# A change to a kernel

A Trainium2 kernel in raw Bass. Each change is traced through the code before it is run; then its result is given, and at the end why.

## The inputs

The reference program's inputs, by name, type and shape:

~~~text
x: float32 [1024, 512]
src: int32 [17408]
dst: int32 [17408]
L0_gnn_W: float32 [512, 512]
L0_gnn_b: float32 [512]
L0_gnn_diffusion_weights: float32 [4]
L0_ffn_Wg: float32 [512, 64]
L0_ffn_bg: float32 [64]
L0_ffn_W1: float32 [64, 512, 256]
L0_ffn_b1: float32 [64, 256]
L0_ffn_W2: float32 [64, 256, 512]
L0_ffn_b2: float32 [64, 512]
L0_ffn_gamma: float32 [512]
L0_ffn_beta: float32 [512]
L1_gnn_W1: float32 [512, 1024]
L1_gnn_att_src1: float32 [8, 128]
L1_gnn_att_dst1: float32 [8, 128]
L1_gnn_b1: float32 [1024]
L1_gnn_W2: float32 [1024, 512]
L1_gnn_att_src2: float32 [8, 64]
L1_gnn_att_dst2: float32 [8, 64]
L1_gnn_b2: float32 [512]
L1_ffn_Wr: float32 [512, 8]
L1_ffn_br: float32 [8]
L1_ffn_W1: float32 [8, 512, 256]
L1_ffn_b1: float32 [8, 256]
L1_ffn_W2: float32 [8, 256, 512]
L1_ffn_b2: float32 [8, 512]
~~~

## The kernel

This version passes the check below. Parts that the changes do not touch are left out, as marked.

~~~python
from contextlib import ExitStack
import concourse.bass as bass
from concourse import mybir
ALU = mybir.AluOpType
ACT = mybir.ActivationFunctionType
F32 = mybir.dt.float32
F32R = mybir.dt.float32r
BF16 = mybir.dt.bfloat16
F16 = mybir.dt.float16
I32 = mybir.dt.int32
U32 = mybir.dt.uint32
X = mybir.AxisListType.X
RMAX = bass.bass_isa.ReduceOp.max
P = 128
KIB = 1024
# ... lines 16 to 18 left out
def build(nc, ins, out):
    x_d, src_d, dst_d = ins["x"], ins["src"], ins["dst"]
    N, D = x_d.shape
    E = src_d.shape[0]
    NT = N // P
    KD = D // P
# ... lines 25 to 29 left out
    HEADS, CH1 = ins["L1_gnn_att_src1"].shape
# ... lines 31 to 38 left out
    with ctx:
# ... lines 40 to 49 left out
        def place(name, shape, dt, at):
            return nc.alloc_sbuf_tensor_at(name, shape, dt, offset=BASE + at)
# ... lines 52 to 54 left out
        PS = ctx.enter_context(nc.psum_tensor("PS", [P, 8, 512], F32))
# ... lines 56 to 63 left out
        before = place("before", [P, P], BF16, 98 * KIB + 768)
# ... lines 65 to 78 left out
        xs_dram = [nc.dram_tensor(f"xs{n}_scratch", (N * k + P, D), F32, kind="Internal").ap() for n, k in ((0, TOPK), (1, 1))]
# ... lines 80 to 92 left out
        def layernorm(name, src, xln, xT, loaded=None, vectors=None):
# ... lines 94 to 96 left out
            with nc.Block() as block:
# ... lines 98 to 123 left out
                def _(act):
# ... lines 125 to 129 left out
                    for t in range(NT):
                        act.wait_ge(s_turned, t + 1)
                        act.copy(xT[:, :, t * P:(t + 1) * P],
# ... lines 133 to 168 left out
        rows = place("rows", [1, 6, NT], F32, 206 * KIB + 256)
        rowi = place("rowi", [1, 3, NT], I32, 206 * KIB + 512)
        both = place("both", [P, 2, N], F32, 176 * KIB)
# ... lines 172 to 184 left out
        s_xt, s_xtm, s_h0, s_hi0, s_lo0 = (sem("h0_" + k) for k in ("turned", "moved", "sum", "hi", "lo"))
# ... lines 186 to 200 left out
        def bank(n):
            return n if n < NT else n % 2
        class Vectors:
# ... lines 204 to 217 left out
            def load(self, sp):
# ... lines 219 to 226 left out
                for j, w in enumerate(("L1_gnn_W1", "L1_gnn_W1", "L1_gnn_W2", "L1_gnn_W2")):
# ... lines 228 to 244 left out
            def summed(self, pe, i):
                name, k, c = self.chunks[i]
                pe.wait_ge(self.s_wtm, i + 1)
                for b in range(4):
# ... lines 249 to 252 left out
                    else:
                        at = (KD + k) * 2 * HEADS
                        to = PS[:, 7, at:at + 2 * HEADS].rearrange("p (a h) -> p a h", a=2)[:, :, 2 * b:2 * b + 2]
# ... lines 256 to 265 left out
            def move_att(self, act):
                act.wait_ge(self.s_attp, 1)
                act.wait_ge(self.s_zero, 1)
                act.copy(self.att1T[:], PS[:, 4, 0:2 * HEADS])
                for a in range(2):
                    for half in range(2):
                        own = slice(half * CH2, (half + 1) * CH2)
                        last = act.copy(self.att2T[own, :, 2 * a + half], PS[own, 4, 2 * HEADS + a * HEADS // 2:
                                                                              2 * HEADS + (a + 1) * HEADS // 2])
                last.then_inc(self.s_attm, 1)
            def move(self, act, first, last):
                for i in range(first, last):
# ... lines 278 to 280 left out
                    act.copy(self.wct[:, i % 2, :], PS[:, 5 + i % 2, :]).then_inc(self.s_wtm, 1)
# ... lines 282 to 284 left out
                act.copy(v1[:].rearrange("p k n -> p (k n)"), PS[:, 7, 0:KD * 2 * HEADS])
                act.copy(v2[:].rearrange("p k n -> p (k n)"), PS[:, 7, KD * 2 * HEADS:(KD + KF) * 2 * HEADS])
        vectors = Vectors()
        with nc.Block() as block:
# ... lines 289 to 299 left out
            def _(pool):
# ... lines 301 to 321 left out
                def own_edge(t):
                    own = slice(t * P, (t + 1) * P)
# ... lines 324 to 329 left out
                for i in range(NT):
                    own = slice(i * P, (i + 1) * P)
# ... lines 332 to 343 left out
            def _(dve):
# ... lines 345 to 370 left out
                LO, HI, CNT, END, BEG, DEL = (rows[:, k, :] for k in range(6))
# ... lines 372 to 467 left out
            def _(act):
                def turned_x(t):
                    act.wait_ge(s_xt, t + 1)
                    act.copy(by_tile(xT, t), PS[:, 4, :].rearrange("p (k n) -> p k n", k=KD)).then_inc(s_xtm, 1)
                def turned_bank(t):
                    at = 4 if t == NT - 1 else 6
                    return PS[:, at:at + 2, :].rearrange("p a (i n) -> p (a i) n", n=P)
                def counts_moved(t):
                    act.copy(by_tile(CT, t), turned_bank(t)).then_inc(s_ctm, 1)
# ... lines 477 to 489 left out
                def higher(t):
                    act.wait_ge(s_h0, t + 1)
                    act.copy(hi_x[:, t, :], PS[:, 5, :]).then_inc(s_hi0, 1)
# ... lines 493 to 502 left out
                for t in range(NT):
                    act.wait_ge(s_tile, t + 1)
                    act.copy(C[:, t, :], PS[:, 2 * (t % 2):2 * (t % 2) + 2, :].rearrange("p a n -> p (a n)")
# ... lines 506 to 528 left out
                for i in range(1, STEPS + 1):
                    for t in range(NT):
# ... lines 531 to 534 left out
                        act.activation(cur[:, n % 4, :], PS[:, bank(n), :], ACT.Copy,
# ... lines 536 to 538 left out
                        if i < STEPS:
                            act.wait_ge(s_cur, n + 1)
                            act.copy(hi[(i + 1) % 2][:, t, :], cur[:, n % 4, :]).then_inc(s_hi, 1)
# ... lines 542 to 544 left out
            def _(pe):
                pe.wait_ge(s_const, 1)
                pe.wait_ge(s_eflt, 1)
                for a, e in enumerate((srcf, dstf)):
# ... lines 549 to 562 left out
                def turn_C(t):
# ... lines 564 to 569 left out
                    at = 4 if t == NT - 1 else 6
                    for i in range(NT):
                        mm = pe.transpose(PS[:, at + i // 4, (i % 4) * P:(i % 4 + 1) * P], C[:, t, i * P:(i + 1) * P],
# ... lines 573 to 614 left out
                def term(n, j, first, last):
# ... lines 616 to 618 left out
                    pe.matmul(PS[:, bank(n), :], adj[:, j, t * P:(t + 1) * P], high, start=first, stop=False)
                    return pe.matmul(PS[:, bank(n), :], adj[:, j, t * P:(t + 1) * P], low, start=False, stop=last)
# ... lines 621 to 639 left out
        def routing(name, X0, K, logits_w, bias_d, b2_d, flat, NB, xs, xln, xT, sb, prefetch, vectors=None):
            s_w, s_log, s_logm, s_exp, s_pick = (sem(f"{name}_{k}") for k in ("w", "logits", "moved", "exp", "pick"))
# ... lines 642 to 656 left out
            with nc.Block() as block:
# ... lines 658 to 701 left out
                def _(act):
# ... lines 703 to 712 left out
                    act.copy(swT[:], PS[0:X0, 0:2, :].rearrange("p a n -> p (a n)")).then_inc(s_twm, 1)
                @block.vector
                def _(dve):
# ... lines 716 to 797 left out
                    rows = cnt if flat else more
                    link(dve.tensor_scalar(nb[:], rows[:], float(P - 1), None, ALU.add))
# ... lines 800 to 834 left out
        def router_buffers(tag, X0, K, NB, flat, at, scratch=None):
# ... lines 836 to 849 left out
            for group in (names, passing):
                if group is passing:
                    made["end"] = at
                    at = at if scratch is None else scratch[0]
                for k, (shape, dt) in group.items():
                    if k == "c0" and scratch is not None:
                        at = scratch[1]
# ... lines 857 to 859 left out
                    made[k] = place(f"{tag}_{k}", shape, dt, at)
                    if k == "M":
                        made["M_at"] = at
                    at += (size + 31) // 32 * 32
            if scratch is None:
                made["end"] = at
# ... lines 866 to 900 left out
        def first_row(eng, table, n, rows):
            return eng.value_load(table[0:1, n:n + 1] if isinstance(n, int) else table[0:1, bass.ds(n, 1)],
                                  min_val=0, max_val=rows)
        def wait(eng, s, v):
            if not isinstance(v, int) or v > 0:
                eng.wait_ge(s, v)
# ... lines 907 to 915 left out
        def experts(tag, blocks, table, W1_d, W2_d, b1_d, xs, ys, rows, loop, s_w, fetched, owner=None, picked=None,
# ... lines 917 to 921 left out
            s_t, s_tm, s_h, s_hm, s_y, s_ym = (sem(tag + "_" + k) for k in ("t", "tm", "h", "hm", "y", "ym"))
            s_b1, s_b1t, s_b1m, s_beta = (sem(tag + "_" + k) for k in ("b1", "b1t", "b1m", "beta"))
            def expert(eng, e):
                if owner is not None and e >= NX:
                    return bass.ds(first_row(eng, owner, e - NX, NX - 1), 1)
                return slice(e, e + 1) if isinstance(e, int) else bass.ds(e, 1)
            with nc.Block() as block:
                @block.gpsimd
                def _(pool):
# ... lines 931 to 934 left out
                    def fetch(e):
                        wait(pool, s_t, e - 3)
                        pool.indirect_dma_start(xg[:, e % 4, :], None, xs[0:rows, :], bass.IndirectOffsetOnAxis(
                            picked[:, e:e + 1], 0), bounds_check=rows - 1, oob_is_err=False).then_inc(s_xg[e % 4], 16)
                    def store(e):
                        pool.wait_ge(s_ym, e + 1)
                        pool.indirect_dma_start(ys[0:rows, :], bass.IndirectOffsetOnAxis(picked[:, e:e + 1], 0),
                                                yo[:, e % 4, :], None, bounds_check=rows - 1, oob_is_err=False
# ... lines 943 to 956 left out
                def _(sp):
# ... lines 958 to 960 left out
                    def body(e, g, j, last):
                        wait(sp, s_y, e - 3)
                        if picked is None:
                            sp.dma_start(xg[:, j % 4, :], xs[bass.ds(first_row(sp, table, e, rows), P), :]
# ... lines 965 to 977 left out
                def _(pe):
# ... lines 979 to 983 left out
                    def turn(e, g, j):
                        pe.wait_ge(s_xg[j % 4], (g * (WR // 4) + j // 4 + 1) * 16)
                        wait(pe, s_tm, e - 1)
# ... lines 987 to 989 left out
                    def hidden(e, g, j):
                        pe.wait_ge(s_w[j], (g + 1) * 32)
                        pe.wait_ge(s_tm, e + 1)
                        wait(pe, s_hm, e - 1)
# ... lines 994 to 997 left out
                        mm.then_inc(s_h, 1)
                    def output(e, j):
                        pe.wait_ge(s_hm, e + 1)
                        wait(pe, s_ym, e - 1)
# ... lines 1002 to 1015 left out
                def _(act):
                    act.wait_ge(s_b1t, 1)
                    act.copy(b1T[:, :, 0:NX], PS[:, 6, 0:HC * NX].rearrange("p (c e) -> p c e", c=HC)).then_inc(s_b1m, 1)
                    act.wait_ge(s_b1m, 1)
                    def body(e, g, j, last):
                        col = expert(act, e)
                        act.wait_ge(s_h, e + 1)
                        wait(act, s_y, e - 1)
# ... lines 1024 to 1026 left out
                        a.then_inc(s_hm, 1)
                        if picked is None and not (isinstance(e, int) and e == 0):
                            store(e - 1, (j + 3) % 4)
                    def store(e, j):
                        e = e if isinstance(e, int) else within(act.snap(e), 0, blocks - 1)
                        row = first_row(act, table, e, rows)
                        act.wait_ge(s_ym, e + 1)
                        wait(act, s_ys[0], 16 * (e + 1))
# ... lines 1035 to 1042 left out
                def _(dve):
                    def turned(e, j):
                        dve.wait_ge(s_t, e + 1)
                        wait(dve, s_h, e - 1)
                        dve.tensor_copy(xgT[:, j % 2, :, :].rearrange("p k n -> p (k n)"), PS[:, j % 2, :]
                                        ).then_inc(s_tm, 1)
                    def moved(e, fours, j):
                        dve.wait_ge(s_y, e + 1)
                        if picked is None:
                            wait(dve, s_ys[0], 16 * (e - 2))
                        else:
                            wait(dve, s_ys[j], 16 * fours)
                        dve.tensor_copy(yo[:, j, :], PS[:, 4 + j % 2, :]).then_inc(s_ym, 1)
                    turned(0, 0)
                    def body(e, g, j, last):
                        if not last:
                            turned(e + 1, (j + 1) % 4)
                        if not (isinstance(e, int) and e == 0):
                            moved(e - 1, g * (WR // 4) + (j - 1) // 4, (j + 3) % 4)
                    loop(dve, body)
                    moved(blocks - 1, (blocks - 1) // 4, (blocks - 1) % 4)
# ... lines 1064 to 1069 left out
        s_t, s_tm, s_h, s_hm, s_y, s_ym = (sem("x1_" + k) for k in ("t", "tm", "h", "hm", "y", "ym"))
        with nc.Block() as block:
# ... lines 1072 to 1094 left out
            def _(pe):
                def body(j):
# ... lines 1097 to 1106 left out
                    mm.then_inc(s_h, 1)
                    pe.wait_ge(s_hm, j + 1)
# ... lines 1109 to 1114 left out
            def _(act):
                def body(j):
                    e = act.value_load(owni[0:1, bass.ds(j, 1)], min_val=0, max_val=NX0 - 1)
                    act.wait_ge(s_h, j + 1)
# ... lines 1119 to 1121 left out
                    a.then_inc(s_hm, 1)
# ... lines 1123 to 1151 left out
        s_free, s_xln, s_xt, s_xtm = (sem("c0_" + k) for k in ("free", "xln", "turned", "moved"))
        s_ab, s_h, s_hq, s_hm, s_hqm = (sem("c0_" + k) for k in ("ab", "h", "hq", "hm", "hqm"))
        with nc.Block() as block:
# ... lines 1155 to 1172 left out
            def _(pe):
# ... lines 1174 to 1180 left out
                for t in range(NT):
# ... lines 1182 to 1190 left out
                    own = slice(t * P, (t + 1) * P)
# ... lines 1192 to 1199 left out
                    if t >= 2:
                        pe.wait_ge(s_hm, t - 1)
# ... lines 1202 to 1205 left out
                    mm.then_inc(s_h, 1)
                    q = slice(t % 2 * FH1 // 2, (t % 2 + 1) * FH1 // 2)
# ... lines 1208 to 1212 left out
            def _(act):
                def h_moved(t):
                    act.wait_ge(s_h, t + 1)
                    act.copy(h1[:, t, 0:HEADS // 2, 0:CH1],
                             PS[:, 4 + t % 2, :].rearrange("p (h c) -> p h c", c=CH1)).then_inc(s_hm, 1)
                    act.wait_ge(s_hq, t + 1)
                    q = slice(t % 2 * FH1 // 2, (t % 2 + 1) * FH1 // 2)
                    act.copy(h1[:, t, HEADS // 2:HEADS // 2 + 2, 0:CH1],
                             PS[:, 6, q].rearrange("p (h c) -> p h c", c=CH1)).then_inc(s_hqm, 1)
# ... lines 1222 to 1225 left out
                for t in range(NT):
# ... lines 1227 to 1233 left out
                    if t:
                        h_moved(t - 1)
                    act.wait_ge(s_xt, t + 1)
                    act.copy(by_tile(xT, t), PS[:, 3, :].rearrange("p (k n) -> p k n", k=KD)).then_inc(s_xtm, 1)
# ... lines 1238 to 1286 left out
                    if t + 1 < NT:
                        summed(t + 1)
                    scaled(t)
                dve.wait_ge(s_ab, NT)
                dve.tensor_copy(ab[:].rearrange("p t h -> p (t h)"), PS[:, 7, 0:NT * 2 * HEADS])
        x2T = place("x2T", [P, KF, N], F32, 16 * KIB)
        as02 = place("as02", [P, NT, HEADS], F32, 97 * KIB + 256)
        b1T2 = place("b1T2", [P, HEADS], F32, 97 * KIB + 512)
        dn = place("dn", [P, 12], F32, 97 * KIB + 544)
        rd = place("rd", [P, 12], F32, 97 * KIB + 608)
        spare = place("spare", [P, HEADS], F32, 97 * KIB + 672)
        mrow = place("mrow", [P, 2, NT], F32, 97 * KIB + 704)
        zx = place("zx", [P, NT], F32, 97 * KIB + 768)
        zy = place("zy", [P, NT], F32, 97 * KIB + 864)
        q4 = place("q4", [P, 2, NT], F32, 97 * KIB + 800)
# ... lines 1302 to 1307 stand in the diff
        A3 = 64 + 2 * HEADS
        masked = place("masked", [P, N], F32, 106 * KIB)
        am = place("am", [P, RING, N], F32, 145 * KIB)
        PT = place("PT", [P, PR, N], F32, 161 * KIB)
        adb = place("adb", [P, 2, N], F32, 185 * KIB)
        qb = place("qb", [P, 2, N], F32, 193 * KIB)
        o1 = place("o1", [P, 9, CH1], F32, 201 * KIB)
        def wide(first_bank):
            return PS[:, first_bank:first_bank + 2, :].rearrange("p a n -> p (a n)")
        a2p = place("a2p", [P, 2, NT * 2 * HEADS], F32, 205 * KIB + 512)
        ab2 = place("ab2", [P, NT * 2 * HEADS], F32, 206 * KIB + 512)
        s_w2 = [lasting(f"W2t{j}") for j in range(2)]
        F2 = HEADS * CH2
        small_at = [193 * KIB + 512]
        def small(name, shape, dt):
# ... lines 1323 to 1327 left out
        class Tail:
# ... lines 1329 to 1378 left out
            def __init__(self, zo, bias, s_max, s_h, s_exp, s_O, s_ev, s_oT, s_all):
                self.zo, self.bias = zo, bias
                self.s_max, self.s_h, self.s_exp, self.s_O, self.s_ev, self.s_oT, self.s_all = (
                    s_max, s_h, s_exp, s_O, s_ev, s_oT, s_all)
# ... lines 1383 to 1401 left out
            def expert(self, eng, e):
                if e < NX1:
                    return slice(e, e + 1)
# ... lines 1405 to 1412 left out
            def load_w1(self, sp, half):
                own = slice(half * NX1 // 2, (half + 1) * NX1 // 2)
                sp.dma_start(self.w1x[:, own, :, :].rearrange("p o k h -> p (o k) h"),
                             ins["L1_ffn_W1"][own].rearrange("o (k p) h -> p (o k) h", p=P)).then_inc(self.s_w1[half], 16)
            def load_w2(self, sp, half):
                own = slice(half * NX1 // 2, (half + 1) * NX1 // 2)
                sp.dma_start(self.w2x[:, own, :, :].rearrange("p o k h -> p (o k) h"),
                             ins["L1_ffn_W2"][own].rearrange("o (k p) h -> p (o k) h", p=P)).then_inc(self.s_w2[half], 16)
            def load_early(self, sp, units):
                sp.wait_ge(self.s_max, NT * HEADS)
                sp.dma_start(self.b1sx[:], ins["L1_ffn_b1"]).then_inc(self.s_b1, 16)
                sp.wait_ge(self.s_h, units)
                self.load_w1(sp, 0)
            def load_late(self, sp):
# ... lines 1427 to 1429 left out
                rows = xs_dram[1][0:N, :].rearrange("(t p) d -> p t d", p=P)
                sp.wait_ge(self.s_xp, 6)
                sp.dma_start(rows[:, :, 0:self.DONE], x[:, :, 0:self.DONE]).then_inc(self.s_table, 16)
# ... lines 1433 to 1435 left out
                sp.dma_start(rows[:, :, self.DONE:], x[:, :, self.DONE:]).then_inc(self.s_table, 16)
# ... lines 1437 to 1484 left out
            def act_end(self, act):
                act.activation(warm[:], ident[:, 0:1], ACT.Sqrt)
                for half in range(2):
                    act.wait_ge(self.s_xt, 7 + half)
                    act.copy(self.xcT[:, half * 512:(half + 1) * 512], PS[:, 4 + half, :]).then_inc(self.s_xtm, 1)
# ... lines 1490 to 1522 left out
            def turn_x(self, pe, c, tiles, bank, first=0):
                for t in tiles:
                    mm = pe.transpose(PS[:, bank, (t - first) * P:(t - first + 1) * P], x[:, t, c * P:(c + 1) * P], ident[:])
                mm.then_inc(self.s_xt, 1)
            def sum_x(self, pe, c, tiles):
                for t in tiles:
# ... lines 1529 to 1642 left out
            def taken(self, dve, tiles, columns, heads):
                dve.wait_ge(self.s_ev, heads)
                dve.tensor_tensor(x[:, tiles, columns], x[:, tiles, columns], self.zo[:, tiles, columns], ALU.add
# ... lines 1646 to 1659 left out
            def dve_pair(self, dve, hd, s):
                A, B, C = slice(0, 2 * P), slice(2 * P, 3 * P), slice(3 * P, 3 * P + CH2)
                if hd == 6 and s < 4:
# ... lines 1663 to 1665 left out
                    self.taken(dve, slice(2 * s, 2 * s + 2), A, 4)
# ... lines 1667 to 1672 left out
                if (hd, s) in ((6, 5), (6, 6)):
                    self.taken(dve, slice(4 * (s - 5), 4 * (s - 5) + 4), B, 6)
# ... lines 1675 to 1686 left out
                if hd == 7 and s == 5:
                    self.taken(dve, slice(0, NT), C, 7)
            def dve_end(self, dve):
                def link(ins_):
                    self.link(dve, ins_)
                def rows(v, n=NX1):
                    return v[:].unsqueeze(2).to_broadcast([P, NT, n])
                def all_rows(v, n=NX1):
                    return v[:].unsqueeze(1).to_broadcast([P, NT, n])
                last = slice(3 * P, 4 * P)
                self.taken(dve, slice(0, NT), slice(3 * P + CH2, 4 * P), 8)
# ... lines 1698 to 1713 left out
                link(dve.tensor_tensor(self.lgx[:], PS[:, 7, 0:NT * NX1].rearrange("p (t e) -> p t e", e=NX1), rows(self.rx),
# ... lines 1715 to 1718 left out
                link(dve.tensor_tensor(self.wx[:], self.lgx[:], rows(self.mx), ALU.is_equal))
                link(dve.tensor_tensor(self.wx[:], self.wx[:], all_rows(self.rev), ALU.mult))
                link(dve.tensor_reduce(self.rk[:], self.wx[:], X, ALU.max))
                dve.tensor_tensor(self.Mb[:], all_rows(self.rev), rows(self.rk), ALU.is_equal).then_inc(self.s_pick, 1)
                link(dve.tensor_tensor(self.M[:], all_rows(self.rev), rows(self.rk), ALU.is_equal))
                dve.scalar_tensor_tensor(self.d0[:], self.mvx[:, :, 0], -1.0, self.rx[:], ALU.mult, ALU.mult)
                dve.tensor_tensor(self.rhs[:, :, 0, :], self.M[:], rows(self.tok), ALU.mult)
                link(dve.tensor_tensor(self.rhs[:, :, 2, :], self.M[:], rows(self.rx), ALU.mult))
                dve.tensor_tensor(self.rhs[:, :, 1, :], self.M[:], rows(self.d0), ALU.mult).then_inc(self.s_rhs, 1)
# ... lines 1728 to 1756 left out
                def moved(e, of):
# ... lines 1758 to 1791 left out
                def places():
# ... lines 1793 to 1797 left out
                    link(dve.tensor_tensor(self.Mc[:], self.jx[:, :, 0:1].rearrange("p j o -> p (j o)").unsqueeze(1
                                           ).to_broadcast([P, NT, MORE]), rows(self.col, MORE), ALU.is_equal))
                    link(dve.tensor_scalar(self.lof[:], self.hif[:], 0.0, None, ALU.is_equal))
                    link(dve.tensor_tensor(self.Mf[:], self.M[:], rows(self.lof), ALU.mult))
                    for n, v in ((0, self.tok), (1, self.d0), (2, self.rx)):
                        dve.tensor_tensor(self.rhs2[:, :, W + n * MORE:W + (n + 1) * MORE], self.Mc[:], rows(v, MORE),
# ... lines 1804 to 1809 left out
                    for v, a, b in ((self.nL, 0, 3), (self.gx, 1, 4)):
                        dve.tensor_tensor(self.rhs2[:, :, a * NX1:(a + 1) * NX1], self.Mf[:], rows(v), ALU.mult)
                        i = dve.tensor_tensor(self.rhs2[:, :, W + b * MORE:W + (b + 1) * MORE], self.Mc[:], rows(v, MORE),
# ... lines 1813 to 1821 left out
                for e in range(NB1):
# ... lines 1823 to 1829 left out
                    if e:
                        moved(e - 1, ofs[e - 1])
# ... lines 1832 to 1852 left out
                dve.wait_ge(self.s_restm, 1)
                dve.wait_ge(self.s_st[n % 4], 16 * (n // 4))
                dve.scalar_tensor_tensor(self.yo4[:, n % 4, :], PS[:, 4 + n % 2, :], self.sc[:, 3, n:n + 1],
                                         self.xg8[:, n % self.G8, :], ALU.mult, ALU.add).then_inc(self.s_last, 1)
            def biased_end(self, dve):
                i = dve.tensor_tensor(self.wx[:, :, 0], self.zmax[:, :, 0], self.zmax[:, :, 1], ALU.max)
                self.link(dve, i)
                self.link(dve, dve.tensor_tensor(self.wx[:, :, 0], self.wx[:, :, 0], self.zmax[:, :, 2], ALU.max))
                dve.tensor_tensor(self.g0[:], self.mx[:], self.mx[:], ALU.subtract)
                dve.tensor_scalar(nmt[:], self.wx[:, :, 0], -1.0, None, ALU.mult).then_inc(self.s_z, 1)
        def attend(tag, KI, CH, xT, W, h, bias_d, adr, qdr, final):
            F = HEADS * CH
            FH = F // 2
            PER = min(512 // (CH + 1), 4)
            NBK = -(-NT // PER)
# ... lines 1868 to 1895 stand in the diff
                if not final:
                    if hd < HEADS - 2:
# ... lines 1898 to 1905 stand in the diff
            def maxima(hd, s):
                if hd == 0:
                    return FIRST[s]
                if s == NT - 1:
                    return ((hd + 3, 0),) if hd + 3 < HEADS else ()
                return tuple((hd + 2, t) for t in LATER.get(s, ())) if hd + 2 < HEADS else ()
            A_ROW = {0: 2, **{8 * (hd - 3) + 6: hd for hd in range(3, HEADS)}}
            Q_AFTER = {1: 1, **{NT * (hd - 1): hd for hd in range(2, HEADS)}}
            def h_before(hd, s):
                return H0 + sum(at < (hd, s) for at in H_AFTER)
            if final:
                bias = place(tag + "_bias", [P, F], F32, 205 * KIB + 512)
                zo = place(tag + "_zo", [P, NT, F], F32, 129 * KIB)
                oT = place(tag + "_oT", [CH + 1, N], F32, 201 * KIB)
            s_ad, s_qb = [sem(f"{tag}_ad{j}") for j in range(2)], [sem(f"{tag}_qb{j}") for j in range(2)]
            s_q0, s_q0m = sem(tag + "_q0"), sem(tag + "_q0_moved")
# ... lines 1922 to 1925 left out
            s_a, s_am, s_row, s_b, s_bm, s_h, s_hm, s_ones, s_as, s_max, s_q, s_qc, s_qrow = (
                sem(f"{tag}_{k}") for k in ("a", "am", "row", "b", "bm", "h", "hm", "ones", "as", "max", "q", "qc",
                                            "qrow"))
            s_bias, s_relu, s_sum, s_all, s_exp, s_O, s_ev, s_tr, s_xm, s_chain = (
                sem(f"{tag}_{k}") for k in ("bias", "relu", "sum", "scores", "exp", "O", "ev", "tr", "xm", "chain"))
# ... lines 1931 to 1934 left out
            tail = Tail(zo, bias, s_max, s_h, s_exp, s_O, s_ev, s_oT, s_all) if final else None
            with nc.Block() as block:
                @block.sync
                def _(sp):
                    if not final:
                        with nc.allow_non_contiguous_dma(reason="one value per head and partition"):
                            sp.dma_start(b1T2[:], bias_d.rearrange("(h c) -> c h", c=CH)).then_inc(s_bias, 16)
                    else:
                        tail.load_first(sp, bias_d)
                    sp.wait_ge(s_am, 1)
                    sp.dma_start(adr, aTs[:]).then_inc(s_row, 16)
                    sp.wait_ge(s_row, 16)
                    for hd in range(HEADS):
                        if hd >= 2:
                            sp.wait_ge(s_exp, NT * (hd - 1))
                        sp.dma_start(adb[:, hd % 2, :], bcast(adr[HEADS + hd], N)).then_inc(s_ad[hd % 2], 16)
                        if hd:
                            sp.wait_ge(s_q, hd + 1)
                            with nc.allow_non_contiguous_dma(reason="one value per tile and partition"):
                                sp.dma_start(qdr[hd].rearrange("(t p) -> p t", p=P), q4[:, hd % 2, :]
                                             ).then_inc(s_qrow, 16)
                            sp.wait_ge(s_qrow, 16 * hd)
                            sp.dma_start(qb[:, hd % 2, :], bcast(qdr[hd], N)).then_inc(s_qb[hd % 2], 16)
                        if not final and hd == 4:
# ... lines 1959 to 1965 stand in the diff
                    if final:
                        tail.load_late(sp)
                @block.gpsimd
                def _(pool):
                    def link(ins, n, s=s_qc):
                        ins.then_inc(s, 1)
                        pool.wait_ge(s, n)
                    def q(hd):
                        pool.wait_ge(s_max, NT * hd + NT)
                        a_dst = ab[:, :, HEADS + hd:HEADS + hd + 1].rearrange("p t o -> p (t o)")
                        link(pool.tensor_tensor(zx[:], mrow[:, hd % 2, :], a_dst, ALU.add), 4 * hd + 1)
                        link(pool.tensor_scalar(zy[:], zx[:], 0.0, SLOPE - 1, ALU.max, ALU.mult), 4 * hd + 2)
                        link(pool.tensor_tensor(zx[:], zx[:], zy[:], ALU.add), 4 * hd + 3)
                        link(pool.tensor_tensor(zx[:], a_dst, zx[:], ALU.subtract), 4 * hd + 4)
                        wait(pool, s_qrow, 16 * (hd - 2))
                        pool.tensor_scalar(q4[:, hd % 2, :], zx[:], 1 / (SLOPE - 1), None, ALU.mult).then_inc(s_q, 1)
                    pool.memset(h[:, :, :, CH:CH + 1], 1.0).then_inc(s_ones, 1)
# ... lines 1983 to 1987 left out
                    for at in (0, 32, 64):
                        own = slice(at, at + 2 * HEADS)
# ... lines 1990 to 2005 left out
                    for k in range(PAIRS):
                        hd, s = k // NT, k % NT
                        if k == 0:
                            pool.wait_ge(s_q0m, 1)
                        elif s == 0:
                            pool.wait_ge(s_qb[hd % 2], 16 * (hd // 2 + hd % 2))
                        wait(pool, s_exp, k - RING + 1)
                        pool.tensor_tensor(am[:, k % RING, :], CT[:, s, :], qb[:, hd % 2, :], ALU.add
# ... lines 2014 to 2026 left out
                def _(act):
                    def relu(k):
# ... lines 2029 to 2031 left out
                        wait(act, s_all, k)
                        act.activation(RELU, adb[:, hd % 2, :], ACT.Relu, bias=ab[:, s, hd:hd + 1]
                                       ).then_inc(s_relu, 1)
                    def exp(k):
                        hd, s = k // NT, k % NT
                        act.wait_ge(s_all, k + 1)
                        wait(act, s_O, k - PR + 1)
                        act.activation(PT[:, k % PR, :], am[:, k % RING, :], ACT.Exp, bias=as02[:, s, hd:hd + 1],
                                       scale=1 - NEG_SLOPE).then_inc(s_exp, 1)
                    def moved(hd):
                        wait(act, s_tr, hd)
                        for half in range(2):
                            act.wait_ge(s_half if half == 0 else s_O, hd + 1 if half == 0 else NT * hd + NT)
                            act.copy(oT[:, half * 512:(half + 1) * 512], PS[0:CH + 1, half, :]).then_inc(s_oT, 1)
                    def next_moved(hd):
                        act.wait_ge(s_a2, hd + 1)
                        wait(act, s_a2s, hd - 1)
                        act.copy(a2p[:, hd % 2, :], PS[:, 3, 0:NT * 2 * HEADS]).then_inc(s_a2m, 1)
                    def out(hd, half):
                        act.wait_ge(s_tr, 2 * hd + half + 1)
                        act.activation(x2T[:, hd, half * 512:(half + 1) * 512], PS[:, turned_bank(hd, half), :], ACT.Relu,
                                       bias=b1T2[:, hd:hd + 1]).then_inc(s_xm, 1)
                    def h_moved(i, bank):
                        act.wait_ge(s_h, i + 1)
                        t, half, columns_in, _ = UNITS[i][0]
                        tiles, heads = len(UNITS[i]), (columns_in.stop - columns_in.start) // CH
                        first = half * HEADS // 2 + columns_in.start // CH if half < 2 else HEADS - 2
                        act.copy(h[:, t:t + tiles, first:first + heads, 0:CH],
                                 PS[:, bank, 0:tiles * heads * CH].rearrange("p (t h c) -> p t h c", h=heads, c=CH)
                                 ).then_inc(s_hm, 1)
                    act.wait_ge(s_a, 1)
                    act.copy(aTs[:], PS[0:2 * HEADS, 4:6, :].rearrange("p a n -> p (a n)")).then_inc(s_am, 1)
                    act.wait_ge(s_am, 1)
                    act.wait_ge(s_sel, 1)
                    act.copy(a3[0:2 * HEADS, :], aTs[:]).then_inc(s_high, 1)
                    h_moved(0, unit_bank(0))
                    act.wait_ge(s_rest, 1)
                    act.copy(mid[:], rest[:]).then_inc(s_mid, 1)
                    h_moved(1, unit_bank(1))
                    act.wait_ge(s_mid, 1)
                    act.copy(a3[32:32 + 2 * HEADS, :], mid[:])
                    act.wait_ge(s_last, 1)
                    act.copy(a3[64:64 + 2 * HEADS, :], rest[:]).then_inc(s_a3, 1)
                    act.activation(warm[:], ident[:, 0:1], ACT.Exp)
# ... lines 2076 to 2086 stand in the diff
                    for k in range(PAIRS):
                        hd, s = k // NT, k % NT
                        if k + 1 < PAIRS:
                            relu(k + 1)
                        exp(k)
# ... lines 2092 to 2098 stand in the diff
                            out(hd - 1, 0)
                        if not final and s == 1 and hd >= 2:
                            out(hd - 2, 1)
                        if not final and s == 3 and hd >= 2:
                            next_moved(hd - 2)
                    if not final:
                        out(HEADS - 2, 1)
                        out(HEADS - 1, 0)
                        out(HEADS - 1, 1)
                    else:
                        moved(HEADS - 1)
                        tail.act_end(act)
                @block.vector
                def _(dve):
                    def link(ins, n, s=s_chain):
                        ins.then_inc(s, 1)
                        dve.wait_ge(s, n)
                    def maxed(hd, t):
                        if t == 0:
                            dve.wait_ge(s_as, hd + 1)
                            wait(dve, s_q, hd - 1)
                        wait(dve, s_max, NT * hd + t)
                        dve.memset(spare[:, t:t + 1], 0.0)
                        dve.tensor_tensor_reduce(masked[:], wide(row_bank(hd)), mask[:, t, :], 1.0, -3.0e38, ALU.subtract, ALU.max,
                                                 mrow[:, hd % 2, t:t + 1]).then_inc(s_max, 1)
                    def counted(k):
                        dve.wait_ge(s_sum, k + 1)
                        dve.wait_ge(s_relu, k + 1)
                        dve.tensor_tensor(am[:, k % RING, :], RELU, am[:, k % RING, :], ALU.add).then_inc(s_all, 1)
                    def normed(hd):
                        if final:
                            dve.wait_ge(s_tr, hd + 1)
                        else:
                            dve.wait_ge(s_O, NT * hd + NT)
                        bank = 2 if final else 0
                        O = PS[:, bank:bank + NBK, 0:PER * (CH + 1)].rearrange("p b (t c) -> p b t c", c=CH + 1)
                        link(dve.tensor_scalar(dn[:, 0:NBK * PER].rearrange("p (b t) -> p b t", t=PER), O[:, :, :, CH],
                                               1e-16, None, ALU.add), 2 * hd + 1)
                        link(dve.reciprocal(rd[:, 0:NBK * PER], dn[:, 0:NBK * PER]), 2 * hd + 2)
                        scale = rd[:, 0:NBK * PER].rearrange("p (b t) -> p b t", t=PER).unsqueeze(3).to_broadcast(
                            [P, NBK, PER, CH])
                        if final:
                            dst = zo[:, :, hd * CH:(hd + 1) * CH]
                        else:
                            wait(dve, s_tr, 2 * hd)
                            dst = o1[:, 0:NBK * PER, :]
                        dst = dst.rearrange("p (b t) c -> p b t c", t=PER)
                        if final:
                            dve.tensor_tensor(dst, O[:, :, :, 0:CH], scale, ALU.mult).then_inc(s_ev, 1)
                        else:
                            for b in range(NBK):
                                dve.tensor_tensor(dst[:, b, :, :], O[:, b, :, 0:CH], scale[:, b, :, :], ALU.mult
                                                  ).then_inc(s_ev, 1)
                    dve.sem_inc(s_bm, 1)
# ... lines 2153 to 2175 left out
                def _(pe):
# ... lines 2177 to 2180 left out
                    def a_row(hd):
                        wait(pe, s_max, NT * (hd if hd > 2 else hd - 1))
                        if hd >= 2:
# ... lines 2184 to 2187 left out
                            mm.then_inc(s_as, 1)
# ... lines 2189 to 2192 left out
                        mm.then_inc(s_as, 1)
                    def h_tile(i, bank):
                        for tile, half, columns_in, columns_out in UNITS[i]:
                            for k in range(KI):
                                mm = pe.matmul(PS[:, bank, columns_out], xT[:, k, tile * P:(tile + 1) * P],
                                               W[half][:, k, columns_in], start=(k == 0), stop=(k == KI - 1))
                        mm.then_inc(s_h, 1)
                    def h_ready(hd, s):
                        wait(pe, s_hm, h_units(hd, s))
                    def gather(hd, s):
                        h_ready(hd, s)
                        pe.wait_ge(s_exp, NT * hd + s + 1)
                        for d in range(NT):
                            if s == 0 and d % PER == 0:
                                wait(pe, s_ev, NBK * (hd - 1) + d // PER + 1)
                            mm = pe.matmul(PS[:, d // PER, (d % PER) * (CH + 1):(d % PER + 1) * (CH + 1)],
                                           PT[:, (NT * hd + s) % PR, d * P:(d + 1) * P], h[:, s, hd, :],
                                           start=(s == 0 and d % PER == 0),
                                           stop=(s == NT - 1 and d in (NT - 1, *range(PER - 1, NT, PER))))
                        mm.then_inc(s_O, 1)
                    def columns(hd, s):
                        h_ready(hd, s)
                        pe.wait_ge(s_exp, NT * hd + s + 1)
                        for half in range(2):
                            if s == 0:
                                wait(pe, s_oT, 2 * hd - 1 + half)
                            mm = pe.matmul(PS[0:CH + 1, half, :], h[:, s, hd, :],
                                           PT[:, (NT * hd + s) % PR, half * 512:(half + 1) * 512], start=(s == 0),
                                           stop=(s == NT - 1))
# ... lines 2222 to 2231 stand in the diff
                        mm.then_inc(s_tr, 1)
                    def turned(hd, half, moved):
                        pe.wait_ge(s_ev, EVS * (hd + 1))
                        if hd < HEADS - 1:
                            wait(pe, s_xm, 2 * hd + half)
                            wait(pe, s_a2m, hd)
                        pe.wait_ge(s_hm, moved)
                        for d in range(NT // 2):
                            mm = pe.transpose(PS[:, turned_bank(hd, half), d * P:(d + 1) * P], o1[:, half * NT // 2 + d, :], ident[:])
                        mm.then_inc(s_tr, 1)
                    def next_scores(hd, bank, first=True, last=True):
                        pe.wait_ge(s_xm, 2 * hd + 2)
                        for t in range(NT):
                            mm = pe.matmul(PS[:, bank, t * 2 * HEADS:(t + 1) * 2 * HEADS], x2T[:, hd, t * P:(t + 1) * P],
                                           v2[:, hd, :], start=first and (last or t == 0),
                                           stop=last and (first or t == NT - 1))
# ... lines 2248 to 2258 left out
                    for i in range(H0):
                        wait(pe, s_hm, i - 1)
                        h_tile(i, unit_bank(i))
                        if i == 0:
                            pe.wait_ge(s_bm, 1)
                            a_row(1)
                        if i == (H0 - 4 if final else 1):
                            q_row(0)
                    pe.wait_ge(s_hm, H0)
                    pe.wait_ge(s_ones, 1)
                    pe.wait_ge(s_max, 2 * NT)
                    turns = 0
                    for k in range(PAIRS):
                        hd, s = k // NT, k % NT
                        if k in A_ROW:
# ... lines 2274 to 2289 stand in the diff
                            next_scores(hd - 2, 3)
                        if not final and s in (4, 7) and hd:
# ... lines 2292 to 2298 stand in the diff
                        turned(HEADS - 1, 1, len(UNITS))
                        next_scores(HEADS - 2, 4, True, False)
                        next_scores(HEADS - 1, 4, False, True)
        W2t = [place(f"W2t{j}", [P, KF, HEADS * CH2 // 2], F32, 177 * KIB) for j in range(2)]
        phase()
        attend("a1", KD, CH1, xT, W1t, h1, ins["L1_gnn_b1"], a_dram[0], q_dram[0], False)
        h2 = place("h2", [P, NT, HEADS, CH2 + 1], F32, 112 * KIB)
        phase()
        attend("a2", KF, CH2, x2T, W2t, h2, ins["L1_gnn_b2"], a_dram[1], q_dram[1], True)
_NAMES = ["x", "src", "dst", "L0_gnn_W", "L0_gnn_b", "L0_gnn_diffusion_weights", "L0_ffn_Wg", "L0_ffn_bg",
          "L0_ffn_W1", "L0_ffn_b1", "L0_ffn_W2", "L0_ffn_b2", "L0_ffn_gamma", "L0_ffn_beta", "L1_gnn_W1",
          "L1_gnn_att_src1", "L1_gnn_att_dst1", "L1_gnn_b1", "L1_gnn_W2", "L1_gnn_att_src2", "L1_gnn_att_dst2",
          "L1_gnn_b2", "L1_ffn_Wr", "L1_ffn_br", "L1_ffn_W1", "L1_ffn_b1", "L1_ffn_W2", "L1_ffn_b2"]
def kernel(**inputs):
# ... lines 2313 to 2325 left out
~~~

## The check

Each version is built for the chip and then run in the instruction-level simulator with its race detector on. The run must end, and the outputs must be finite and agree with the reference within bounds. A version can fail by a data race, a semaphore race, a deadlock, NaN or inf, wrong values, a read of memory that it has not written, or a refusal by the build. The simulator fills memory that was never written with NaN and refuses most reads of bytes that still belong to an earlier tile.

## Change 1, to the kernel above

~~~diff
--- before.py
+++ after.py
@@ -1302,6 +1302,7 @@
         RING = 4
         PR = 4
         aTs = place("aTs", [2 * HEADS, N], F32, 102 * KIB)
+        rl = place("rl", [P, N], F32, 102 * KIB)
         a3 = place("a3", [P, N], BF16, 110 * KIB)
         sel = place("sel", [P, 2 * HEADS], BF16, 97 * KIB + 896)
         warm = place("warm", [P, 1], F32, 97 * KIB + 928)
@@ -1868,28 +1869,36 @@
             SLOPE = 1 / NEG_SLOPE
             PAIRS = HEADS * NT
             EVS = 1 if final else NBK
-            RELU = wide(4)
+            RELU = rl[:] if final else wide(4)
             SECOND = 2 if final else 1
             def turned_bank(hd, half):
                 return 3 if hd < HEADS - 1 else 6 + half
             def row_bank(hd):
                 return SECOND if hd == 1 else 6
             def unit_bank(i):
-                return i % 2 if final else (0, 3, 0)[i]
+                if final:
+                    return i % 2 if i < H0 else 4 + i % 2
+                return (0, 3, 0)[i] if i < H0 else 3
             FQ = FH // 2
             quarters = [[(t + n, 1, slice(q * FQ, (q + 1) * FQ), slice(n * FQ, (n + 1) * FQ)) for n in range(2)]
                         for q in range(2) for t in range(0, NT, 2)]
+            UP_FRONT = 6
             if final:
-                UNITS = [[(t, 0, slice(0, FH), slice(0, FH))] for t in range(NT)] + quarters
-                H0 = 6
-                H_AT = (0, 1), (0, 3), (1, 1), (1, 5), (2, 1), (2, 5), (3, 5), (4, 1), (4, 5), (5, 1)
+                UNITS = [[(t, 0, slice(0, FH), slice(0, FH))] for t in range(UP_FRONT)]
+                for half, tiles in ((0, range(UP_FRONT, NT)), (1, range(NT))):
+                    UNITS += [[(t, half, slice(q * FQ, (q + 1) * FQ), slice(0, FQ))] for q in range(2) for t in tiles]
+                H0 = UP_FRONT
+                FIRST_HALF = UP_FRONT + 2 * (NT - UP_FRONT)
+                H_AT = ((0, 1), (0, 2), (0, 3), (0, 4),
+                        (1, 1), (1, 4), (1, 6), (2, 1), (2, 4), (2, 6), (3, 0), (3, 3),
+                        (3, 5), (3, 7), (4, 1), (4, 4), (4, 6), (5, 1), (5, 4), (5, 6))
             else:
                 UNITS = [[(NT - 1, 0, slice(0, FH), slice(0, FH))], [(NT - 1, 1, slice(0, FQ), slice(0, FQ))],
                          *([(t, 2, slice(0, FQ), out) for t, _, _, out in unit] for unit in quarters[NT // 2:])]
                 H0 = 3
                 H_AT = (0, 1), (0, 5), (1, 1)
             H_AFTER = dict(zip(H_AT, range(H0, len(UNITS))))
-            LATE = 3 if final else 2
+            LATE = 2
             H_MOVED = {(hd + (s + LATE) // NT, (s + LATE) % NT): i for (hd, s), i in H_AFTER.items()}
             assert H0 + len(H_AT) == len(UNITS)
             def h_units(hd, s):
@@ -1898,8 +1907,8 @@
                         return 2 if s == NT - 1 else 0
                     return 2 + s // 2 + 1
                 if hd < HEADS // 2:
-                    return s + 1
-                return NT + (hd - HEADS // 2) // 2 * (NT // 2) + s // 2 + 1
+                    return s + 1 if s < UP_FRONT else UP_FRONT + hd // 2 * (NT - UP_FRONT) + s - UP_FRONT + 1
+                return FIRST_HALF + (hd - HEADS // 2) // 2 * NT + s + 1
             FIRST = {**{s: ((2, s),) for s in range(5)}, 5: ((2, 5), (2, 6)), 6: ((2, 7),), 7: ((3, 0),)}
             LATER = ({0: (1,), 1: (2,), 2: (3,), 3: (4,), 5: (5, 6), 6: (7,)} if final else
                      {0: (1,), 2: (2,), 3: (3,), 4: (4, 5), 5: (6,), 6: (7,)})
@@ -1959,7 +1968,7 @@
                             sp.wait_ge(s_hm, len(UNITS))
                             sp.dma_start(W2t[0][:], W2_d[:, :, 0:HEADS * CH2 // 2]).then_inc(s_w2[0], 16)
                         if final and hd == 1:
-                            sp.wait_ge(s_h, NT)
+                            sp.wait_ge(s_h, FIRST_HALF)
                             sp.dma_start(W2t[1][:], W2_d[:, :, HEADS * CH2 // 2:]).then_inc(s_w2[1], 16)
                         if final and hd == HEADS - 2:
                             tail.load_early(sp, len(UNITS))
@@ -2076,11 +2085,13 @@
                     for i in range(2, H0 - 3):
                         h_moved(i, unit_bank(i))
                     act.wait_ge(s_q0, 1)
-                    act.copy(qb[:, 0, :], RELU).then_inc(s_q0m, 1)
+                    act.copy(qb[:, 0, :], wide(4)).then_inc(s_q0m, 1)
                     if not final:
                         act.wait_ge(s_bias, 16)
                     act.wait_ge(s_bm, 2)
                     act.wait_ge(s_q0m, 1)
+                    if final:
+                        act.wait_ge(s_as, 2)
                     relu(0)
                     for i in range(max(2, H0 - 3), H0 - 1 if final else H0):
                         h_moved(i, unit_bank(i))
@@ -2092,7 +2103,7 @@
                         if final and k == 0:
                             h_moved(H0 - 1, unit_bank(H0 - 1))
                         if (hd, s) in H_MOVED:
-                            h_moved(H_MOVED[hd, s], 3)
+                            h_moved(H_MOVED[hd, s], unit_bank(H_MOVED[hd, s]))
                         if final and s == 0 and hd:
                             moved(hd - 1)
                         if not final and s == 6 and hd:
@@ -2222,10 +2233,9 @@
                             if half == 0 and s == NT - 1:
                                 mm.then_inc(s_half, 1)
                         mm.then_inc(s_O, 1)
-                    def rows(hd, moved):
+                    def rows(hd):
                         pe.wait_ge(s_oT, 2 * hd + 2)
                         wait(pe, s_ev, hd)
-                        wait(pe, s_hm, moved)
                         for d in range(NT):
                             mm = pe.transpose(PS[:, 2 + d // PER, (d % PER) * (CH + 1):(d % PER + 1) * (CH + 1)],
                                               oT[:, d * P:(d + 1) * P], ident[0:CH + 1, 0:CH + 1])
@@ -2274,16 +2284,16 @@
                             a_row(A_ROW[k])
                         columns(hd, s) if final else gather(hd, s)
                         if (hd, s) in H_AFTER:
-                            wait(pe, s_hm, H_AFTER[hd, s])
                             if final:
-                                if H_AFTER[hd, s] == NT:
+                                wait(pe, s_hm, max(H0, H_AFTER[hd, s] - 1))
+                                if H_AFTER[hd, s] == FIRST_HALF:
                                     pe.wait_ge(s_w2[1], 16)
-                                wait(pe, s_ev, hd if s > 2 else hd - 1)
                             else:
+                                wait(pe, s_hm, H_AFTER[hd, s])
                                 wait(pe, s_xm, turns)
-                            h_tile(H_AFTER[hd, s], 3)
+                            h_tile(H_AFTER[hd, s], unit_bank(H_AFTER[hd, s]))
                         if final and s == 2 and hd:
-                            rows(hd - 1, h_before(hd, s))
+                            rows(hd - 1)
                         if final:
                             tail.pe_pair(pe, hd, s)
                         if not final and s == 1 and hd >= 2:
@@ -2292,7 +2302,7 @@
                             turned(hd - 1, s // 7, h_before(hd, s))
                             turns += 1
                     if final:
-                        rows(HEADS - 1, len(UNITS))
+                        rows(HEADS - 1)
                         tail.pe_end(pe)
                     else:
                         turned(HEADS - 1, 0, len(UNITS))
~~~

### Trace

1. The diff in order.
 - `rl`, [P, N] F32, is placed at 102 KiB, the address of `aTs`.
 - `RELU` becomes `rl[:]` when `final`. `unit_bank` gives 4 + i % 2 for late final units, and 3 for late non-final ones.
 - `UNITS`, `H0`, `FIRST_HALF` and `H_AT` are rebuilt for `final`; `LATE` becomes 2; `h_units` gets new counts.
 - The SP wait before the `W2t[1]` load becomes `s_h` >= `FIRST_HALF`.
 - ACT: the first `qb` copy reads `wide(4)`, `s_as` >= 2 is awaited before `relu(0)`, and late moves use `unit_bank`.
 - PE: `rows` loses its `s_hm` wait; `h_tile` in the pair loop gets new waits and bank; the `s_ev` wait there goes.

2. Bytes of `rl`: N = 1024 (halves of 512, NT = 8), so 4096 B per partition, 102 to 106 KiB. `masked` starts at 106 and `a3` at 110, so among the printed names only `aTs` is overlapped. Who still reads `aTs` when `relu(0)` writes?
 - SP's `dma_start(adr, aTs[:])` signals `s_row`; SP waits 16 before the `adb` loads. `relu` reads `adb`; its opening lines 2029 to 2031 are left out, and that is where a wait on `s_ad` would stand. With such a wait the DMA read is ordered before the write.
 - ACT's own `act.copy(a3[0:2 * HEADS, :], aTs[:])` signals `s_high`. ACT later waits on `s_rest` and `s_last`, whose producers are not printed; the names read as remainders formed after the high part.
 - PE's `a_row` has a path for hd < 2 which is left out and may read `aTs`. Rows 0 and 1 give `s_as` = 2, and the new wait covers both. `s_q0`, also awaited, covers `q_row(0)`.
 The alias is covered on every side that shows.

3. Can the new `s_as` wait hang? PE runs `a_row(1)` at i == 0, after `s_bm` >= 1, and its own `s_max` threshold is NT * 0 = 0. `q_row(0)` comes at i = H0 - 4 = 2, later in PE order. ACT already waited `s_q0` before reaching the new wait, so both rows were issued ahead of something ACT has already seen. No cycle.

4. Operands. `relu` writes [128, 1024] SBUF from `adb[:, hd % 2, :]`, the same shape. `counted` adds `RELU` and `am`, both SBUF from partition 0, so the two-quadrant hazard the Trainium skill describes for VectorE does not arise. Reuse: `relu(k)` waits `s_all` >= k, hence `counted(k-1)` has read `rl`; `counted(k)` waits `s_relu` >= k + 1. Each byte is written before it is read.

5. Units by hand. `CH2` is 64 (two halves fill 128 partitions), HEADS = 8, so FH = 256 and FQ = 128. Units 0 to 5 are tiles 0 to 5, half 0. Units 6, 7 are tiles 6, 7 with heads 0, 1; units 8, 9 the same tiles with heads 2, 3. Units 10 to 17 are heads 4, 5 and units 18 to 25 heads 6, 7. `H_AT` has 4 + 8 + 8 = 20 entries and 6 + 20 = 26, so the assertion holds. `h_moved` on unit 8: half 0, columns 128:256, heads = 2, first = 2, and it reads `PS[:, 4, 0:128]`, which `h_tile` wrote at `slice(0, FQ)`.

6. `h_units`: hd 0, s 6 gives 7 and s 7 gives 8; hd 2 gives 9 and 10; hd 4 gives 11 to 18; hd 6 gives 19 to 26. Each equals index + 1 of the unit that holds those columns. Is each unit moved before PE blocks on it? Unit 6 is made at (0,1) and moved in ACT's trip (0,3), needed at (0,6). Unit 17 at (3,3) is moved at (3,5), needed at (4,7). Unit 25 at (5,6) is moved at (6,0), needed at (6,7). All precede their use.

7. Bank reuse. Unit i waits `s_hm` >= max(6, i - 1), so unit i - 2, the previous owner of its bank, has been moved. Unit 6 in bank 4 waits 6. The earlier owner, `q_row(0)`, was read by the `qb` copy; ACT waits `s_q0m` on it long before `h_moved(5)` signals 6. Unit 7 in bank 5 has the same cover. Unit 8 at (0,3) waits 7, which is unit 6 moved in ACT trip 3; unit 9 at (0,4) waits 8, moved in trip 4.
 Does ACT trip 4 need PE beyond (0,4)? It does `relu(5)` on `s_all` 5, `exp(4)` with `s_O` >= 1, then the move of unit 7, whose tile was issued at (0,2). DVE's `counted(4)` needs only the relu and the sum. The tight case closes without a cycle. Unit 16 at (3,0) waits for unit 14, moved at (2,6); unit 20 at (4,1) waits for unit 18, moved at (3,7).
 PE in one of banks 4 and 5 with ACT in the other is no collision, because the Trainium skill puts collisions at one bank and quadrant.

8. Weights. Both `W2t` entries sit at 177 KiB, so loading the second destroys the first. The last half-0 unit is index 9, at (0,4), and raises `s_h` to 10 = `FIRST_HALF`; SP awaits that. The Trainium skill states that matmuls complete in program order, so 10 implies all earlier reads. Unit 10 at (1,1) waits `s_w2[1]` >= 16. SP reaches the load after `s_q` >= 2, which rests on `s_max` 16, a value PE itself awaited before pair 0. No circle.

9. Removed waits. `rows` writes banks 2 and 3. Formerly late units used bank 3; now final units use 0, 1, 4 and 5, so `s_hm` and the `s_ev` wait before `h_tile` guard nothing there. `rows` still waits `s_ev` >= hd for `normed`, and `row_bank(1)` = 2 was finished by `s_max` 2 * NT before the pairs.

10. The tail. `load_early` takes len(UNITS) = 26, reached at (5,6), while SP waits there at hd 6 after `s_exp` 40. PE's (5,6) needs no `adb` of head 7. `act_end` reads banks 4 and 5 from transposes whose ordering is in left-out lines; those banks formerly held `RELU` until the last pair, so such writes had to come late, and the last unit is moved at (6,0). Whether the tail places a buffer at 102 to 106 KiB while `rl` lives cannot be seen: lines 1329 to 1378 are left out.

11. Layer 1: `unit_bank` gives (0, 3, 0) and then 3, `LATE` was already 2, its `s_hm` and `s_xm` waits remain, and `RELU` stays `wide(4)`. `FIRST_HALF` is only evaluated under `final`. Unchanged behaviour.

12. Weighing. No printed line yields a fault. The riskiest new access is `relu(0)` writing `rl` over `aTs`; `act.wait_ge(s_as, 2)`, SP's `s_row` wait ahead of `adb`, and ACT's `s_rest` wait cover it. What remains is a hidden tail buffer at that address, or an unseen tail use of banks 4 and 5. A pass is forecast.

Verdict before the run: it passes the check (chance of passing: 79 in 100).

### Result

The version passed the check. It also gave the right result on a Trainium2 chip.

## Why change 1 passed

A near version failed with a data race:

~~~text
PsumBankConflict: PSUM bank conflict (core 0): Activation READ(PS) and the earlier PE WRITE(PS) both use PSUM bank 3, partitions 0-31, and nothing orders them: the earlier instruction is PE instruction #2925 and engine Activation is only synchronized with PE instructions through #2915.
Prior Instruction I-10652 :  PE Matmult out=[dt.float32@PS_set+1792:[[4096, 128], [1, 128]]] in=[dt.float32@W2t0_6185_set+1792:[[2048, 128], [1, 128]], dt.float32@x2T_6102_set+8064:[[8192, 128], [1, 128]]] start_tensor_calc=False stop_tensor_calc=True tile_size=(128, 128) tile_position=(0, 0)  update:S[a2_h]++1
[cut]
~~~

From that version to this one (the hunks that bear on the fault; 7 others are left out):

~~~diff
--- before.py
+++ after.py
@@ -1303,4 +1303,5 @@
         PR = 4
         aTs = place("aTs", [2 * HEADS, N], F32, 102 * KIB)
+        rl = place("rl", [P, N], F32, 102 * KIB)
         a3 = place("a3", [P, N], BF16, 110 * KIB)
         sel = place("sel", [P, 2 * HEADS], BF16, 97 * KIB + 896)
@@ -1869,6 +1870,5 @@
             PAIRS = HEADS * NT
             EVS = 1 if final else NBK
-            RELU = wide(4)
-            TURNED = PS[:, 2:4, :].rearrange("p a n -> p (a n)")[:, 512 - 7 * (CH + 1):512 + CH + 1]
+            RELU = rl[:] if final else wide(4)
             SECOND = 2 if final else 1
             def turned_bank(hd, half):
@@ -1877,18 +1877,17 @@
                 return SECOND if hd == 1 else 6
             def unit_bank(i):
-                return i % 2 if final else (0, 3, 0)[i]
+                if final:
+                    return i % 2 if i < H0 else 4 + i % 2
+                return (0, 3, 0)[i] if i < H0 else 3
             FQ = FH // 2
             quarters = [[(t + n, 1, slice(q * FQ, (q + 1) * FQ), slice(n * FQ, (n + 1) * FQ)) for n in range(2)]
                         for q in range(2) for t in range(0, NT, 2)]
+            UP_FRONT = 6
             if final:
-                def piece(n, t, half, q):
-                    return [(t, half, slice(q * FQ, (q + 1) * FQ), slice((n % 3 + 1) * FQ, (n % 3 + 2) * FQ))]
-                UP_FRONT = 6
-                order = ([(t, 0, q) for q in range(2) for t in range(UP_FRONT, NT)] +
-                         [(t, 1, q) for q in range(2) for t in range(NT)])
-                UNITS = ([[(t, 0, slice(0, FH), slice(0, FH))] for t in range(UP_FRONT)] +
-                         [piece(n, *what) for n, what in enumerate(order)])
+                UNITS = [[(t, 0, slice(0, FH), slice(0, FH))] for t in range(UP_FRONT)]
+                for half, tiles in ((0, range(UP_FRONT, NT)), (1, range(NT))):
+                    UNITS += [[(t, half, slice(q * FQ, (q + 1) * FQ), slice(0, FQ))] for q in range(2) for t in tiles]
                 H0 = UP_FRONT
-                W1_UNITS = UP_FRONT + 2 * (NT - UP_FRONT)
+                FIRST_HALF = UP_FRONT + 2 * (NT - UP_FRONT)
                 H_AT = ((0, 1), (0, 2), (0, 3), (0, 4),
                         (1, 1), (1, 4), (1, 6), (2, 1), (2, 4), (2, 6), (3, 0), (3, 3),
@@ -2104,5 +2104,5 @@
                             h_moved(H0 - 1, unit_bank(H0 - 1))
                         if (hd, s) in H_MOVED:
-                            h_moved(H_MOVED[hd, s], 3)
+                            h_moved(H_MOVED[hd, s], unit_bank(H_MOVED[hd, s]))
                         if final and s == 0 and hd:
                             moved(hd - 1)
@@ -2288,11 +2286,11 @@
                         if (hd, s) in H_AFTER:
                             if final:
-                                wait(pe, s_hm, max(H0, H_AFTER[hd, s] - 2))
-                                if H_AFTER[hd, s] == W1_UNITS:
+                                wait(pe, s_hm, max(H0, H_AFTER[hd, s] - 1))
+                                if H_AFTER[hd, s] == FIRST_HALF:
                                     pe.wait_ge(s_w2[1], 16)
                             else:
                                 wait(pe, s_hm, H_AFTER[hd, s])
                                 wait(pe, s_xm, turns)
-                            h_tile(H_AFTER[hd, s], 3)
+                            h_tile(H_AFTER[hd, s], unit_bank(H_AFTER[hd, s]))
                         if final and s == 2 and hd:
                             rows(hd - 1)
~~~

The easiest place to break is PE writing a late unit while ACT still moves the previous one. In the near version every late unit went to one bank: `h_tile(H_AFTER[hd, s], 3)`, with `piece` giving three column ranges and the wait `max(H0, H_AFTER[hd, s] - 2)`.

The message's write is at 1792 = 3 * 512 + 256, columns 256 to 383 of bank 3. The weight offset 1792 = 7 * 256 is k = 7, q = 0; the `x2T` offset 8064 = 7 * 1024 + 896 is tile 7. That is unit 7, which waited only for `s_hm` >= 6, so unit 6 could still be being read. The message does not name the ACT instruction; likely it is `h_moved` on unit 6. Disjoint columns do not help: the deciding rule, in the Trainium skill's PSUM page and in the message, goes by bank and partitions.

Now `return i % 2 if i < H0 else 4 + i % 2` puts units 6 and 7 in banks 4 and 5. `max(H0, H_AFTER[hd, s] - 1)` makes unit 8 wait for `s_hm` >= 7, so unit 6 has left bank 4. `RELU = rl[:] if final else wide(4)` freed those banks, and the early `qb` copy out of them precedes ACT's later moves.

The trace in hindsight. The forecast was right. Step 7 decided it: unit i waits until unit i - 2, the previous owner of its bank, is moved, and neighbouring units use different banks. Recounting its numbers, and those of steps 5, 6 and 8, agrees with the code. Step 2 rested on left-out lines for the start of `relu`, the readers of `aTs` in `a_row` and the producers behind `s_rest`. Step 7 took the banks of `q_row(0)` from the `qb` copy; step 10 left the tail open. The pass settles for the simulator the doubts about the `rl` alias, a tail buffer at that address and the tail's use of banks 4 and 5; the chip run gave the right result.

To carry over. When matmul outputs are rotated so that one engine drains while PE fills, check that neighbours lie in different PSUM banks, not just different columns, and that the reuse wait covers the drain of the bank's last owner.
